# Step table of the software pipeline, per-layer weight loading on the sync queue, and an early activation at the head of the scalar program

A Trainium2 kernel in raw Bass, reviewed for correctness before it was run.

## The reference

~~~python
import numpy as np
import jax
import jax.numpy as jnp
def _softmax(x, axis=-1):
    return jax.nn.softmax(x, axis=axis)
def _gelu(x):
    return jax.nn.gelu(x, approximate=True)
def _silu(x):
    return jax.nn.silu(x)
def _sigmoid(x):
    return jax.nn.sigmoid(x)
def _layernorm(x, axis=-1, eps=1e-05):
    m = jnp.mean(x, axis=axis, keepdims=True)
    v = jnp.var(x, axis=axis, keepdims=True)
    return (x - m) / jnp.sqrt(v + eps)
def _scatter_add(tgt, idx, src, axis=0):
    return tgt.at[idx].add(src)
def _segment_sum(src, seg, n):
    return jax.ops.segment_sum(src, seg, n)
kernel_name = 'mk_gnn_resnorm_d2_gnn_r8_ee3a6b'
def setup_inputs(seed: int=0):
    np.random.seed(seed)
    _w = jnp.asarray
    def _rec_inputs():
        import jax
        import jax.numpy as jnp
        _gk = jax.random.key(seed)
        x = -0.0002117 + 1 * jax.random.normal(jax.random.fold_in(_gk, 1), (6250, 512), jnp.float32)
        src = jax.random.randint(jax.random.fold_in(_gk, 2), (100000,), 0, 6250, jnp.int32)
        dst = jax.random.randint(jax.random.fold_in(_gk, 3), (100000,), 0, 6250, jnp.int32)
        _o = jnp.argsort(dst, stable=True)
        src = src[_o]
        dst = dst[_o]
        return (x, src, dst)
    x, src, dst = _rec_inputs()
    def _L0_gnn_setup():
        import jax, jax.numpy as jnp
        import numpy as np
        N_NODES = 6250
        N_EDGES = 18750
        D_IN = 512
        D_OUT = 512
        LN_EPS = 1e-05
        key = jax.random.key(seed)
        k_x, k_e, k_ws, k_wn = jax.random.split(key, 4)
        x = jax.random.normal(k_x, (N_NODES, D_IN), dtype=jnp.float32)
        edge_index = jax.random.randint(k_e, (2, N_EDGES), 0, N_NODES, dtype=jnp.int64)
        scale = 1.0 / np.sqrt(D_IN)
        w_self = jax.random.normal(k_ws, (D_OUT, D_IN), dtype=jnp.float32) * scale
        w_neigh = jax.random.normal(k_wn, (D_OUT, D_IN), dtype=jnp.float32) * scale
        bias = jnp.zeros((D_OUT,), dtype=jnp.float32)
        gamma = jnp.ones((D_OUT,), dtype=jnp.float32)
        beta = jnp.zeros((D_OUT,), dtype=jnp.float32)
        return {'x': x, 'edge_index': edge_index, 'w_self': w_self, 'w_neigh': w_neigh, 'bias': bias, 'gamma': gamma, 'beta': beta}
    _L0_gnn_all = _L0_gnn_setup()
    _L0_gnn_in = {k: v for k, v in _L0_gnn_all.items() if k in ('w_self', 'w_neigh', 'bias', 'gamma', 'beta')}
    del _L0_gnn_all
    def _L1_gnn_setup():
        import jax, jax.numpy as jnp
        import numpy as np
        N_NODES = 6250
        N_EDGES = 187500
        D = 512
        LN_EPS = 1e-05
        def _layer_norm(x, gamma, beta):
            mu = jnp.mean(x, axis=-1, keepdims=True)
            var = jnp.mean(jnp.square(x - mu), axis=-1, keepdims=True)
            return (x - mu) * jax.lax.rsqrt(var + LN_EPS) * gamma + beta
        key = jax.random.key(seed)
        ks = jax.random.split(key, 8)
        scale = 1.0 / np.sqrt(D)
        return {'node_feature': jax.random.normal(ks[0], (N_NODES, D), dtype=jnp.float32), 'edge_index': jax.random.randint(ks[1], (2, N_EDGES), 0, N_NODES, dtype=jnp.int32), 'W_l': jax.random.uniform(ks[2], (D, D), jnp.float32, -scale, scale), 'b_l': jnp.zeros((D,), jnp.float32), 'W_r': jax.random.uniform(ks[3], (D, D), jnp.float32, -scale, scale), 'gamma': jnp.ones((D,), jnp.float32), 'beta': jnp.zeros((D,), jnp.float32)}
    _L1_gnn_all = _L1_gnn_setup()
    _L1_gnn_in = {k: v for k, v in _L1_gnn_all.items() if k in ('W_l', 'b_l', 'W_r', 'gamma', 'beta')}
    del _L1_gnn_all
    return {'x': x, 'src': src, 'dst': dst, 'L0_gnn_w_self': _L0_gnn_in['w_self'], 'L0_gnn_w_neigh': _L0_gnn_in['w_neigh'], 'L0_gnn_bias': _L0_gnn_in['bias'], 'L0_gnn_gamma': _L0_gnn_in['gamma'], 'L0_gnn_beta': _L0_gnn_in['beta'], 'L1_gnn_W_l': _L1_gnn_in['W_l'], 'L1_gnn_b_l': _L1_gnn_in['b_l'], 'L1_gnn_W_r': _L1_gnn_in['W_r'], 'L1_gnn_gamma': _L1_gnn_in['gamma'], 'L1_gnn_beta': _L1_gnn_in['beta']}
def reference(x, src, dst, L0_gnn_w_self, L0_gnn_w_neigh, L0_gnn_bias, L0_gnn_gamma, L0_gnn_beta, L1_gnn_W_l, L1_gnn_b_l, L1_gnn_W_r, L1_gnn_gamma, L1_gnn_beta):
    import jax
    import jax.numpy as jnp
    def _L0_gnn_ref(x, edge_index, w_self, w_neigh, bias, gamma, beta):
        import jax, jax.numpy as jnp
        import numpy as np
        N_NODES = 6250
        N_EDGES = 18750
        D_IN = 512
        D_OUT = 512
        LN_EPS = 1e-05
        n = x.shape[0]
        s, d = (edge_index[0], edge_index[1])
        agg = jax.ops.segment_sum(x[s], d, num_segments=n)
        cnt = jax.ops.segment_sum(jnp.ones(s.shape[0], x.dtype), d, num_segments=n)
        agg = agg / jnp.maximum(cnt, 1.0)[:, None]
        h = x @ w_self.T + agg @ w_neigh.T + bias
        mu = jnp.mean(h, axis=-1, keepdims=True)
        var = jnp.mean(jnp.square(h - mu), axis=-1, keepdims=True)
        hn = (h - mu) * jax.lax.rsqrt(var + LN_EPS) * gamma + beta
        return jax.nn.relu(hn)
    def _L1_gnn_ref(node_feature, edge_index, W_l, b_l, W_r, gamma, beta):
        import jax, jax.numpy as jnp
        import numpy as np
        N_NODES = 6250
        N_EDGES = 187500
        D = 512
        LN_EPS = 1e-05
        def _layer_norm(x, gamma, beta):
            mu = jnp.mean(x, axis=-1, keepdims=True)
            var = jnp.mean(jnp.square(x - mu), axis=-1, keepdims=True)
            return (x - mu) * jax.lax.rsqrt(var + LN_EPS) * gamma + beta
        n = node_feature.shape[0]
        residual = node_feature
        h = _layer_norm(node_feature, gamma, beta)
        src, dst = (edge_index[0], edge_index[1])
        summed = jax.ops.segment_sum(h[src], dst, num_segments=n)
        cnt = jax.ops.segment_sum(jnp.ones((src.shape[0],), h.dtype), dst, num_segments=n)
        mean = summed / jnp.maximum(cnt, 1.0)[:, None]
        out = mean @ W_l.T + b_l + h @ W_r.T
        out = jax.nn.relu(out)
        return out + residual
    edge_index = jnp.stack([src, dst])
    x = _layernorm(x + _L0_gnn_ref(x, edge_index, L0_gnn_w_self, L0_gnn_w_neigh, L0_gnn_bias, L0_gnn_gamma, L0_gnn_beta), axis=-1)
    x = _layernorm(x + _L1_gnn_ref(x, edge_index, L1_gnn_W_l, L1_gnn_b_l, L1_gnn_W_r, L1_gnn_gamma, L1_gnn_beta), axis=-1)
    return x
_drawn_inputs = setup_inputs
def setup_inputs(seed=0):
    import zlib
    import numpy as np
    out = dict(_drawn_inputs(seed))
    spreads = {'L0_gnn_bias': (0.0, 0.1),
     'L0_gnn_gamma': (1.0, 0.2),
     'L0_gnn_beta': (0.0, 0.1),
     'L1_gnn_b_l': (0.0, 0.1),
     'L1_gnn_gamma': (1.0, 0.2),
     'L1_gnn_beta': (0.0, 0.289)}
    factors = {}
    for name, (base, spread) in spreads.items():
        noise = np.random.default_rng([zlib.crc32(name.encode()), seed]).standard_normal(out[name].shape)
        drawn = base * np.exp(spread * noise) if base else spread * noise
        out[name] = jnp.asarray(drawn.astype(out[name].dtype))
    for name, factor in factors.items():
        out[name] = (out[name] * factor).astype(out[name].dtype)
    return out
~~~

## The kernel before

This version passed the check below.

~~~python
from contextlib import ExitStack
import concourse.bass as bass
from concourse import mybir
F32 = mybir.dt.float32
F32R = mybir.dt.float32r
I32 = mybir.dt.int32
ALU = mybir.AluOpType
ACT = mybir.ActivationFunctionType
AX_X = mybir.AxisListType.X
N, E, D = 6250, 100000, 512
EPS = 1e-5
PN = 125
NT = N // PN
MAIN = 16
TAIL = MAIN
CH = MAIN + 1
CAP = CH * 128
GROUP = 4
GROUPS = MAIN // GROUP
KC = D // 128
WHOLE = (1, 3, 4, TAIL)
SPLIT = tuple(c for c in range(CH) if c not in WHOLE)
NS = len(SPLIT)
PARTS = 8
ER = E // 125
GT = E // 125
HI = 64
FAR = 1.0e6
DX = D + 2
C_ID, C_IOTA, C_THR, C_TRI, C_ONE = 0, 128, 256, 384, 512
C_THRC, C_BASE, C_DUMP = 640, 641, 641 + NT
C_EPS = C_DUMP + 1
C_ALL = C_EPS + 1
def constants(np):
    c = np.zeros((128, C_ALL), np.float32)
    p = np.arange(128)
    c[:, C_ID:C_ID + 128] = np.eye(128)
    c[:, C_IOTA:C_IOTA + 128] = p
    thr = np.where(p < HI, PN * p, PN * (p - HI + 1))
    c[:, C_THR:C_THR + 128] = thr
    c[:, C_TRI:C_TRI + 128] = p[None, :] < p[:, None]
    c[:, C_ONE:C_ONE + 128] = 1.0
    c[:, C_THRC] = thr
    c[:, C_BASE:C_BASE + NT] = PN * np.arange(NT)
    c[:, C_DUMP] = N + p
    c[:, C_EPS] = EPS
    return c
def wait(eng, sem, value):
    if not isinstance(value, int) or value > 0:
        eng.wait_ge(sem, value)
def hold(eng, sem, value, tick):
    wait(eng, sem, value)
    if not isinstance(value, int):
        eng.sem_inc(tick, 1)
C_OWNT, C_OWNC, C_OWN = 0, 3, 5
C_RC, C_MEAN, C_MEANT, C_MEANC, C_MEANP = 5, 6, 8, 11, 12
C_HB, C_HG, C_DEV0, C_HA, C_U, C_HS, C_DEV1, C_SHIFT, C_X1, C_H1 = 3, 4, 5, 7, 8, 9, 10, 12, 13, 15
def over_periods(eng, period):
    period(0, 0, 0, -1, True, False, False)
    period(1, 1, 0, 0, True, True, False)
    with eng.Fori(1, NT // 2) as i:
        period(2 * i, 0, i, i - 1, True, True, True)
        period(2 * i + 1, 1, i, i, True, True, True)
    period(NT, 0, NT // 2, NT // 2 - 1, False, True, True)
    period(NT + 1, 1, NT // 2, NT // 2, False, False, True)
def last_in_slot(n, i):
    if i >= PARTS:
        return n * MAIN + SPLIT[i - PARTS] + 1
    last = max(q for q in range(NS) if q % PARTS == i)
    return (n - 1) * MAIN + SPLIT[last] + 1
def build(nc, x, src, dst, wT, vecs, consts, out, h1, x1, sums):
    with ExitStack() as ctx:
        def sb(name, shape, dt=F32):
            return ctx.enter_context(nc.sbuf_tensor(name, shape, dt))
        def pb(name, shape, dt=F32):
            return ctx.enter_context(nc.psum_tensor(name, shape, dt))
        def sem(name):
            return ctx.enter_context(nc.semaphore(name))
        cst = sb("cst", [128, C_ALL])
        w = sb("w", [128, 2, 2, KC, D])
        vec = sb("vec", [128, 6, D])
        ident = cst[:, C_ID:C_ID + 128]
        iota = cst[:, C_IOTA:C_IOTA + 128]
        ones = cst[:, C_ONE:C_ONE + 128]
        rows = sb("rows", [128, CH, D])
        scratch = rows[:, :, :].rearrange("p c d -> p (c d)")
        dall = sb("dall", [125, ER + 1], I32)
        dallf = scratch[0:125, 0:ER + 1]
        before = sb("before", [125, 128])
        rowf = sb("rowf", [128, 1])
        rowi = sb("rowi", [128, 1], I32)
        drow = sb("drow", [128, ER], I32)
        fallf = scratch[0:125, 3072:3072 + ER]
        drowf, drowl = scratch[:, 1024:1024 + ER], scratch[:, 2048:2048 + ER]
        below = sb("below", [128, 1])
        far = sb("far", [128, 1])
        startc = sb("startc", [128, 1])
        falls = sb("falls", [125, 1])
        startr = sb("startr", [1, NT])
        starti = sb("starti", [1, NT + 2], I32)
        length = sb("length", [1, NT])
        tails = sb("tails", [1, NT], I32)
        tailf = sb("tailf", [1, 2, 2 * NT])
        landed = sb("landed", [1, 2 * NT], I32)
        longest = sb("longest", [1, 1])
        flags = sb("flags", [1, 3])
        flagi = sb("flagi", [1, 1], I32)
        base = sb("base", [128, NT])
        wsrc = sb("wsrc", [128, (NT + 2) * CH], I32)
        wdst = sb("wdst", [128, (NT + 2) * CH], I32)
        idx = sb("idx", [128, 2, CH], I32)
        key = sb("key", [128, 2, CH])
        hot = sb("hot", [128, CH, 128], F32R)
        high = sb("high", [128, PARTS, D], F32R)
        low = sb("low", [128, PARTS, D], F32R)
        ones2 = sb("ones2", [128, 2], F32R)
        xs = sb("xs", [128, 2, D])
        xr = sb("xr", [128, 2, D])
        xT = sb("xT", [128, 2, KC, 128])
        agg = sb("agg", [128, 2, D])
        aT = sb("aT", [128, 2, KC, 128])
        ext = sb("ext", [125, DX])
        cntm = sb("cntm", [128, 2])
        rcnt = sb("rcnt", [128, 2])
        rcall = sb("rcall", [128, NT])
        hb = sb("hb", [128, D])
        hg = sb("hg", [128, D])
        ha = sb("ha", [128, D])
        u = sb("u", [128, D])
        hs = sb("hs", [128, D])
        squares = sb("squares", [128, D])
        xr2 = sb("xr2", [128, 2, D])
        total = sb("total", [128, 2])
        nmean = sb("nmean", [128, 2])
        spread = sb("spread", [128, 2])
        sd = sb("sd", [128, 2])
        rstd = sb("rstd", [128, 2])
        shift = sb("shift", [128, 1])
        var1 = sb("var1", [128, 1])
        sd1 = sb("sd1", [128, 1])
        rstd1 = sb("rstd1", [128, 1])
        scale1 = sb("scale1", [128, 1])
        x1o = sb("x1o", [128, 2, D])
        h1o = sb("h1o", [128, 2, D])
        gi = sb("gi", [125, 2], I32)
        gf = sb("gf", [125, 1])
        grow = sb("grow", [125, DX])
        gold = sb("gold", [125, DX])
        same = sb("same", [125, 125])
        mask = sb("mask", [125, 125])
        rank = sb("rank", [125, 3])
        gto = sb("gto", [125, 1], I32)
        psA = pb("psA", [128, 2, D])
        psC = pb("psC", [128, 2, D])
        psX = pb("psX", [128, KC, 128])
        psT = pb("psT", [128, KC, 128])
        psH = pb("psH", [128, 2, D])
        s_const, s_w, s_vec, s_dall = sem("s_const"), sem("s_w"), sem("s_vec"), sem("s_dall")
        s_starti, s_landed, s_pad, s_drow, s_tick, s_link = sem("s_starti"), sem("s_landed"), sem("s_pad"), sem("s_drow"), sem("s_tick"), sem("s_link")
        s_before, s_rowi, s_startc, s_falls, s_flagr, s_flag = [sem("s_" + n) for n in ("before", "rowi", "startc", "falls", "flagr", "flag")]
        s_pcount, s_pstart, s_pfalls, s_pflag = [sem("s_p" + n) for n in ("count", "start", "falls", "flag")]
        s_win = [sem(f"s_win{k}") for k in range(2)]
        s_idx = sem("s_idx")
        s_desc = sem("s_desc")
        s_row = [sem(f"s_row{c}") for c in range(CH)]
        s_used = sem("s_used")
        s_high, s_low = sem("s_high"), sem("s_low")
        s_key, s_hot = sem("s_key"), sem("s_hot")
        s_xs = [sem(f"s_xs{k}") for k in range(2)]
        s_xt, s_xT = sem("s_xt"), sem("s_xT")
        s_cnt, s_rc, s_rca = sem("s_cnt"), sem("s_rc"), sem("s_rca")
        s_agg, s_at, s_aT = sem("s_agg"), sem("s_at"), sem("s_aT")
        s_ext, s_extu = sem("s_ext"), sem("s_extu")
        s_h = sem("s_h")
        s_hb, s_hg, s_ha, s_u, s_hs, s_x1, s_h1, s_xr2 = [sem("s_" + n) for n in ("hb", "hg", "ha", "u", "hs", "x1", "h1", "xr2")]
        s_nmean, s_spread, s_sd, s_rstd = [[sem(f"s_{n}_{b}") for b in range(2)] for n in ("nmean", "spread", "sd", "rstd")]
        s_shift, s_var1, s_sd1, s_rstd1, s_scale1 = [sem("s_" + n) for n in ("shift", "var1", "sd1", "rstd1", "scale1")]
        s_stx = [sem(f"s_stx{k}") for k in range(2)]
        s_sth = [sem(f"s_sth{k}") for k in range(2)]
        s_base, s_extz, s_zero, s_gi, s_gr, s_gf, s_gd, s_same, s_gs, s_gnew, s_gto, s_gout, s_gone = [
            sem("s_" + n) for n in ("base", "extz", "zero", "gi", "gr", "gf", "gd", "same", "gs", "gnew", "gto", "gout", "gone")]
        s_gstep = sem("s_gstep")
        block = ctx.enter_context(nc.Block())
        table = [x, h1]
        T = NT
        @block.sync
        def _(sp):
            sp.dma_start(cst[:, :], consts).then_inc(s_const, 16)
            sp.dma_start(dall[:, 0:ER], dst.rearrange("(p e) -> p e", p=125)).then_inc(s_dall, 16)
            sp.wait_ge(s_pad, 1)
            with nc.allow_non_contiguous_dma(reason="one column of the next row's first edges"):
                sp.dma_start(dall[0:124, ER:ER + 1],
                             dst.rearrange("(p e) -> p e", p=125)[1:125, 0:1]).then_inc(s_dall, 16)
            def load_window(t, k, j):
                hold(sp, s_win[k], 64 * j, s_tick)
                at = sp.value_load(starti[0:1, bass.ds(t, 1)], min_val=0, max_val=E - CAP)
                for column, edges in ((wsrc, src), (wdst, dst)):
                    sp.dma_start(column[:, bass.ds(t * CH, MAIN)],
                                 edges[bass.ds(at, MAIN * 128)].rearrange("(p c) -> p c", c=MAIN)).then_inc(s_win[k], 16)
                    sp.dma_start(column[:, bass.ds(t * CH + TAIL, 1)],
                                 edges[bass.ds(at + MAIN * 128, 128)].rearrange("(p c) -> p c", c=1)).then_inc(s_win[k], 16)
            sp.wait_ge(s_starti, 1)
            load_window(0, 0, 0)
            load_window(1, 1, 0)
            sp.dma_start(w[:, :, :, :, :].rearrange("p l s c d -> p (l s c d)"), wT).then_inc(s_w, 16)
            sp.dma_start(vec[:, :, :], vecs.rearrange("p (v d) -> p v d", v=6)).then_inc(s_vec, 16)
            sp.wait_ge(s_flag, 1)
            flag = sp.value_load(flagi[0:1, 0:1], min_val=0, max_val=1)
            for L in range(2):
                def load_rows(t, k, j):
                    hold(sp, s_u, t + L * T - 1, s_tick)
                    hold(sp, s_xt, t + L * T - 1, s_tick)
                    sp.dma_start(xs[0:PN, k, :], table[L][bass.ds(t * PN, PN), :]).then_inc(s_xs[k], 16)
                    if L == 1:
                        sp.dma_start(xr[0:PN, k, :], x1[bass.ds(t * PN, PN), :]).then_inc(s_xs[k], 16)
                def tile(t, k, j):
                    if L == 0:
                        load_window(t + 2, k, j + 1)
                    load_rows(t, k, j)
                    with sp.If(flag):
                        hold(sp, s_extu, t + L * T, s_tick)
                        sp.dma_start(ext[:, :], sums[bass.ds(t * PN, PN), :]).then_inc(s_ext, 16)
                def store(t, k, j):
                    hold(sp, s_x1, t + L * T + 1, s_tick)
                    sp.dma_start((x1 if L == 0 else out)[bass.ds(t * PN, PN), :], x1o[0:PN, k, :]).then_inc(s_stx[k], 16)
                    if L == 0:
                        hold(sp, s_h1, t + 1, s_tick)
                        sp.dma_start(h1[bass.ds(t * PN, PN), :], h1o[0:PN, k, :]).then_inc(s_sth[k], 16)
                if L == 1:
                    for k in range(2):
                        sp.wait_ge(s_sth[k], 16 * (NT // 2))
                        sp.wait_ge(s_stx[k], 16 * (NT // 2))
                with sp.If(flag):
                    if L == 0:
                        sp.wait_ge(s_extz, 1)
                    else:
                        sp.wait_ge(s_ext, 16 * NT)
                        sp.wait_ge(s_extz, 2)
                    with sp.Fori(0, NT + 1) as i:
                        sp.dma_start(sums[bass.ds(i * PN, PN), :], ext[:, :]).then_inc(s_zero, 16)
                        hold(sp, s_zero, 16 * (i + 1 + L * (NT + 1)), s_tick)
                    with sp.Fori(0, GT) as g:
                        sp.dma_start(gi[:, 0:1], src[bass.ds(g * 125, 125)].rearrange("(p c) -> p c", c=1)).then_inc(s_gi, 16)
                        sp.dma_start(gi[:, 1:2], dst[bass.ds(g * 125, 125)].rearrange("(p c) -> p c", c=1)).then_inc(s_gi, 16)
                        hold(sp, s_gone, g + L * GT + 1, s_tick)
                tile(0, 0, 0)
                tile(1, 1, 0)
                with sp.Fori(1, NT // 2) as i:
                    tile(2 * i, 0, i)
                    store(2 * i - 2, 0, i - 1)
                    tile(2 * i + 1, 1, i)
                    store(2 * i - 1, 1, i - 1)
                store(NT - 2, 0, NT // 2 - 1)
                store(NT - 1, 1, NT // 2 - 1)
            for k in range(2):
                sp.wait_ge(s_stx[k], 16 * NT)
                sp.wait_ge(s_win[k], 64 * (NT // 2 + 1))
        @block.gpsimd
        def _(pool):
            pool.memset(dall[:, ER:ER + 1], 1 << 20).then_inc(s_pad, 1)
            hold(pool, s_rowi, 1, s_tick)
            pool.indirect_dma_start(drow[:, :], None, dst.rearrange("(p e) -> p e", p=125),
                                    bass.IndirectOffsetOnAxis(ap=rowi[:, 0:1], axis=0)).then_inc(s_drow, 16)
            hold(pool, s_flag, 1, s_tick)
            flag = pool.value_load(flagi[0:1, 0:1], min_val=0, max_val=1)
            for L in range(2):
                with pool.If(flag):
                    if L == 1:
                        for k in range(2):
                            hold(pool, s_sth[k], 16 * (NT // 2), s_tick)
                    hold(pool, s_zero, 16 * (NT + 1) * (L + 1), s_tick)
                    with pool.Fori(0, GT) as g:
                        n = g + L * GT
                        hold(pool, s_gi, 32 * (n + 1), s_tick)
                        pool.indirect_dma_start(grow[:, 0:D], None, table[L],
                                                bass.IndirectOffsetOnAxis(ap=gi[:, 0:1], axis=0)).then_inc(s_gr, 16)
                        pool.indirect_dma_start(gold[:, :], None, sums,
                                                bass.IndirectOffsetOnAxis(ap=gi[:, 1:2], axis=0)).then_inc(s_gr, 16)
                        hold(pool, s_gnew, n + 1, s_tick)
                        hold(pool, s_gto, n + 1, s_tick)
                        pool.indirect_dma_start(sums, bass.IndirectOffsetOnAxis(ap=gto[:, 0:1], axis=0),
                                                gold[:, :], None).then_inc(s_gout, 16)
                        hold(pool, s_gout, 16 * (n + 1), s_tick)
                        pool.sem_inc(s_gone, 1)
                def gather(k, c):
                    pool.indirect_dma_start(rows[:, c, :], None, table[L],
                                            bass.IndirectOffsetOnAxis(ap=idx[:, k, c:c + 1], axis=0),
                                            engine_sem=s_desc).then_inc(s_row[c], 16)
                def tile(t, k, j):
                    if L == 0:
                        hold(pool, s_win[k], 64 * (j + 1), s_tick)
                    hold(pool, s_desc, (t + L * T - 1) * CH, s_tick)
                    pool.tensor_copy(idx[:, k, :], wsrc[:, bass.ds(t * CH, CH)]).then_inc(s_idx, 1)
                    hold(pool, s_idx, t + L * T + 1, s_tick)
                    if L == 1 and isinstance(t, int) and t == 0:
                        for b in range(2):
                            hold(pool, s_sth[b], 16 * (NT // 2), s_tick)
                    hold(pool, s_landed, 1, s_tick)
                    tail = pool.value_load(tails[0:1, bass.ds(t, 1)], min_val=0, max_val=1)
                    for c in range(MAIN):
                        if c == MAIN - 1:
                            hold(pool, s_used, (t + L * T) * MAIN, s_tick)
                            with pool.If(tail):
                                gather(k, TAIL)
                            with pool.Else():
                                pool.sem_inc(s_desc, 1)
                        if c in SPLIT:
                            hold(pool, s_low, (t + L * T - 1) * NS + SPLIT.index(c) + 1, s_tick)
                        else:
                            hold(pool, s_used, (t + L * T - 1) * MAIN + c + 1, s_tick)
                        gather(k, c)
                tile(0, 0, 0)
                tile(1, 1, 0)
                with pool.Fori(1, NT // 2) as i:
                    tile(2 * i, 0, i)
                    tile(2 * i + 1, 1, i)
        @block.tensor
        def _(pe):
            pe.wait_ge(s_const, 16)
            pe.wait_ge(s_before, 1)
            pe.matmul(psT[:, 0, 0:1], before[:, :], ones[0:125, 0:1], start=True, stop=True).then_inc(s_pcount, 1)
            pe.wait_ge(s_falls, 1)
            pe.matmul(psT[0:1, 0, 0:1], falls[:, :], ones[0:125, 0:1], start=True, stop=True).then_inc(s_pfalls, 1)
            pe.wait_ge(s_startc, 1)
            pe.matmul(psA[0:1, 0, 0:128], startc[:, :], ident, start=True, stop=True).then_inc(s_pstart, 1)
            pe.wait_ge(s_flagr, 1)
            pe.matmul(psX[:, 0, 0:1], ones[0:1, :], flags[:, 2:3], start=True, stop=True).then_inc(s_pflag, 1)
            pe.wait_ge(s_flag, 1)
            flag = pe.value_load(flagi[0:1, 0:1], min_val=0, max_val=1)
            pe.wait_ge(s_base, 1)
            for L in range(2):
                with pe.If(flag):
                    with pe.Fori(0, GT) as g:
                        n = g + L * GT
                        pe.wait_ge(s_gf, n + 1)
                        pe.matmul(psT[0:125, 0, 0:125], gf[:, 0:1].to_broadcast([125, 125]), ident[0:125, 0:125],
                                  start=True, stop=True).then_inc(s_gd, 1)
                        pe.wait_ge(s_same, n + 1)
                        pe.wait_ge(s_gr, 32 * (n + 1))
                        pe.matmul(psX[0:125, 0, 0:2], same[:, :], grow[:, D:DX], start=True, stop=True)
                        pe.matmul(psA[0:125, 0, :], same[:, :], grow[:, 0:D], start=True, stop=True).then_inc(s_gs, 1)
                def visit(t, k, c):
                    n = t + L * T
                    if c == 0:
                        wait(pe, s_agg, n - 1)
                        if L == 0:
                            wait(pe, s_cnt, n - 1)
                    pe.wait_ge(s_hot, n * GROUPS + c // GROUP + 1)
                    if c in SPLIT:
                        pe.wait_ge(s_low, n * NS + SPLIT.index(c) + 1)
                    else:
                        pe.wait_ge(s_row[c], 16 * (n + 1))
                    first, last = c == 0, c == MAIN - 1
                    if last:
                        pe.wait_ge(s_landed, 1)
                        tail = pe.value_load(tails[0:1, bass.ds(t, 1)], min_val=0, max_val=1)
                        with pe.If(tail):
                            pe.wait_ge(s_row[TAIL], pe.value_load(landed[0:1, bass.ds(n, 1)], min_val=16, max_val=32 * NT))
                            if L == 0:
                                pe.matmul(psC[0:PN, k, 0:2], hot[:, TAIL, 0:PN], ones2[:, :], start=False, stop=False)
                            pe.matmul(psA[0:PN, k, :], hot[:, TAIL, 0:PN].bitcast(F32), rows[:, TAIL, :],
                                      start=False, stop=False)
                    if L == 0:
                        pe.matmul(psC[0:PN, k, 0:2], hot[:, c, 0:PN], ones2[:, :], start=first, stop=last)
                    if last:
                        with pe.If(flag):
                            pe.wait_ge(s_ext, 16 * (n + 1))
                            if L == 0:
                                pe.matmul(psC[0:PN, k, 0:2], ident[0:PN, 0:PN], ext[:, D:DX],
                                          start=False, stop=False, skip_group_check=True)
                            pe.matmul(psA[0:PN, k, :], ident[0:PN, 0:PN], ext[:, 0:D], start=False, stop=False,
                                      skip_group_check=True).then_inc(s_extu, 1)
                    if c in SPLIT:
                        b = SPLIT.index(c) % PARTS
                        pe.matmul(psA[0:PN, k, :], hot[:, c, 0:PN], high[:, b, :], start=first, stop=False)
                        pe.matmul(psA[0:PN, k, :], hot[:, c, 0:PN], low[:, b, :], start=False,
                                  stop=last).then_inc(s_used, 1)
                    else:
                        pe.matmul(psA[0:PN, k, :], hot[:, c, 0:PN].bitcast(F32), rows[:, c, :], start=first,
                                  stop=last).then_inc(s_used, 1)
                def product(n, k, source, s, q):
                    m = pe.matmul(psH[0:PN, k, :], source[:, k, q, 0:PN], w[:, L, s, q, :],
                                  start=(s == 0 and q == 0), stop=(s == 1 and q == KC - 1))
                    if s == 1 and q == KC - 1:
                        m.then_inc(s_h, 1)
                def dense_step(t, k, j, c):
                    n = t + L * T
                    if c == C_OWNT:
                        pe.wait_ge(s_xs[k], 16 * (j + 1) if L == 0 else 16 * (NT // 2) + 32 * (j + 1))
                        wait(pe, s_xT, n)
                        for q in range(KC):
                            m = pe.transpose(psX[:, q, 0:PN], xs[0:PN, k, q * 128:(q + 1) * 128], ident[0:PN, 0:PN])
                        m.then_inc(s_xt, 1)
                    if c == C_MEANT:
                        pe.wait_ge(s_agg, n + 1)
                        wait(pe, s_aT, n)
                        for q in range(KC):
                            m = pe.transpose(psT[:, q, 0:PN], agg[0:PN, k, q * 128:(q + 1) * 128], ident[0:PN, 0:PN])
                        m.then_inc(s_at, 1)
                    if C_OWN <= c < C_OWN + KC:
                        if c == C_OWN:
                            pe.wait_ge(s_w, 16)
                            pe.wait_ge(s_xT, n + 1)
                            wait(pe, s_hb if L == 0 else s_ha, n - 1)
                        product(n, k, xT, 0, c - C_OWN)
                    if C_MEANP <= c < C_MEANP + KC:
                        if c == C_MEANP:
                            pe.wait_ge(s_aT, n + 1)
                        product(n, k, aT, 1, c - C_MEANP)
                def period(t, k, j, jp, chunks, dense, norms):
                    for c in range(MAIN):
                        if chunks:
                            visit(t, k, c)
                        if dense:
                            dense_step(t - 1, 1 - k, jp, c)
                over_periods(pe, period)
        @block.scalar
        def _(act):
            act.wait_ge(s_const, 16)
            eps = cst[0:PN, C_EPS:C_EPS + 1]
            for L in range(2):
                def split(t, k, c):
                    n, i = t + L * T, SPLIT.index(c)
                    act.wait_ge(s_row[c], 16 * (n + 1))
                    wait(act, s_used, last_in_slot(n, i))
                    act.activation(high[:, i % PARTS, :], rows[:, c, :], ACT.Copy).then_inc(s_high, 1)
                def dense_step(t, k, c):
                    n = t + L * T
                    if c == C_OWNC:
                        act.wait_ge(s_xt, n + 1)
                        act.activation(xT[:, k, :, 0:PN], psX[:, :, 0:PN], ACT.Copy).then_inc(s_xT, 1)
                    if c == C_MEAN:
                        act.wait_ge(s_used, MAIN * (n + 1))
                        act.wait_ge(s_rc, n + 1)
                        act.activation(agg[0:PN, k, :], psA[0:PN, k, :], ACT.Copy,
                                       scale=rcnt[0:PN, k:k + 1]).then_inc(s_agg, 1)
                    if c == C_MEANC:
                        act.wait_ge(s_at, n + 1)
                        act.activation(aT[:, k, :, 0:PN], psT[:, :, 0:PN], ACT.Copy).then_inc(s_aT, 1)
                def deviation(n, b, rows_sb):
                    act.wait_ge(s_nmean[b], n + 1)
                    act.activation(squares[0:PN, :], rows_sb, ACT.Square, bias=nmean[0:PN, b:b + 1],
                                   accum_out=spread[0:PN, b:b + 1]).then_inc(s_spread[b], 1)
                    act.wait_ge(s_spread[b], n + 1)
                    act.activation(sd[0:PN, b:b + 1], spread[0:PN, b:b + 1], ACT.Sqrt, bias=eps,
                                   scale=1.0 / D).then_inc(s_sd[b], 1)
                def norm_step(t, k, j, c):
                    n = t + L * T
                    if c == C_DEV0 and L == 0:
                        deviation(n, 0, hb[0:PN, :])
                    if c == 0 and L == 1:
                        act.wait_ge(s_xs[k], 16 * (NT // 2) + 32 * (j + 1))
                        wait(act, s_u, n - 1)
                        act.activation(xr2[0:PN, k, :], xr[0:PN, k, :], ACT.Copy, scale=2.0).then_inc(s_xr2, 1)
                    if c == C_DEV1:
                        deviation(n, 1, u[0:PN, :])
                    if c == C_X1:
                        act.wait_ge(s_shift, n + 1)
                        wait(act, s_stx[k], 16 * (j + L * (NT // 2)))
                        act.activation(x1o[0:PN, k, :], u[0:PN, :], ACT.Identity, bias=shift[0:PN, :],
                                       scale=rstd[0:PN, 1:2]).then_inc(s_x1, 1)
                        if L == 0:
                            act.wait_ge(s_var1, n + 1)
                            act.activation(sd1[0:PN, :], var1[0:PN, :], ACT.Sqrt, bias=eps, scale=1.0 / D).then_inc(s_sd1, 1)
                def period(t, k, j, jp, chunks, dense, norms):
                    for c in range(MAIN):
                        if chunks and c in SPLIT:
                            split(t, k, c)
                        if dense:
                            dense_step(t - 1, 1 - k, c)
                        if norms and chunks:
                            norm_step(t - 2, k, j - 1, c)
                    for c in range(MAIN):
                        if norms and not chunks:
                            norm_step(t - 2, k, j - 1, c)
                over_periods(act, period)
        @block.vector
        def _(v):
            linked = [0]
            def link(ins):
                linked[0] += 1
                ins.then_inc(s_link, 1)
                v.wait_ge(s_link, linked[0])
            link(v.memset(grow[:, D:DX], 1.0))
            link(v.memset(starti[:, :], 0))
            v.wait_ge(s_const, 16)
            link(v.tensor_copy(ones2[:, :], ones[:, 0:2]))
            v.wait_ge(s_dall, 32)
            link(v.tensor_copy(dallf[:, :], dall[:, :]))
            v.tensor_scalar(before[:, :], cst[0:125, C_THR:C_THR + 128], dallf[:, ER - 1:ER], None,
                            ALU.is_gt).then_inc(s_before, 1)
            v.wait_ge(s_pcount, 1)
            link(v.tensor_scalar(rowf[:, :], psT[:, 0, 0:1], 124.0, None, ALU.min))
            v.tensor_copy(rowi[:, :], rowf[:, :]).then_inc(s_rowi, 1)
            link(v.tensor_tensor(fallf[:, :], dallf[:, 0:ER], dallf[:, 1:ER + 1], ALU.is_gt))
            v.tensor_reduce(falls[:, :], fallf[:, :], AX_X, ALU.add).then_inc(s_falls, 1)
            v.wait_ge(s_drow, 16)
            link(v.tensor_copy(drowf[:, :], drow[:, :]))
            link(v.tensor_scalar(drowl[:, :], drowf[:, :], cst[:, C_THRC:C_THRC + 1], None, ALU.is_lt))
            link(v.tensor_reduce(below[:, :], drowl[:, :], AX_X, ALU.add))
            v.scalar_tensor_tensor(out=startc[:, :], in0=rowf[:, :], scalar=float(ER), in1=below[:, :],
                                   op0=ALU.mult, op1=ALU.add).then_inc(s_startc, 1)
            v.wait_ge(s_pstart, 1)
            link(v.tensor_scalar(startr[:, :], psA[0:1, 0, 0:NT], float(E - CAP), None, ALU.min))
            v.tensor_copy(starti[:, 0:NT], startr[:, :]).then_inc(s_starti, 1)
            link(v.tensor_tensor(length[:, :], psA[0:1, 0, HI:HI + NT], startr[:, :], ALU.subtract))
            link(v.tensor_scalar(tails[:, :], length[:, :], MAIN * 128 + 0.5, None, ALU.is_gt))
            link(v.tensor_reduce(longest[:, :], length[:, :], AX_X, ALU.max))
            v.wait_ge(s_pfalls, 1)
            link(v.tensor_scalar(flags[:, 0:1], psT[0:1, 0, 0:1], 0.5, None, ALU.is_gt))
            link(v.tensor_scalar(flags[:, 1:2], longest[:, :], CAP + 0.5, None, ALU.is_gt))
            v.tensor_tensor(flags[:, 2:3], flags[:, 0:1], flags[:, 1:2], ALU.max).then_inc(s_flagr, 1)
            v.wait_ge(s_flagr, 1)
            v.tensor_copy(flagi[:, :], flags[:, 2:3]).then_inc(s_flag, 1)
            v.wait_ge(s_pflag, 1)
            link(v.tensor_scalar(far[:, :], psX[:, 0, 0:1], FAR, None, ALU.mult))
            v.tensor_scalar(base[:, :], cst[:, C_BASE:C_BASE + NT], far[:, 0:1], None, ALU.add).then_inc(s_base, 1)
            for L in range(2):
                link(v.tensor_scalar(tailf[:, 0, L * NT:(L + 1) * NT], tails[:, :], 16.0, None, ALU.mult))
            span, b = 1, 0
            while span < 2 * NT:
                link(v.tensor_copy(tailf[:, 1 - b, 0:span], tailf[:, b, 0:span]))
                link(v.tensor_tensor(tailf[:, 1 - b, span:], tailf[:, b, span:], tailf[:, b, 0:2 * NT - span], ALU.add))
                span, b = 2 * span, 1 - b
            v.tensor_copy(landed[:, :], tailf[:, b, :]).then_inc(s_landed, 1)
            v.wait_ge(s_base, 1)
            v.wait_ge(s_flag, 1)
            flag = v.value_load(flagi[0:1, 0:1], min_val=0, max_val=1)
            def general(L):
                v.memset(ext[:, :], 0.0).then_inc(s_extz, 1)
                with v.Fori(0, GT) as g:
                    n = g + L * GT
                    v.wait_ge(s_gi, 32 * (n + 1))
                    v.tensor_copy(gf[:, :], gi[:, 1:2]).then_inc(s_gf, 1)
                    v.wait_ge(s_gd, n + 1)
                    v.tensor_scalar(same[:, :], psT[0:125, 0, 0:125], gf[:, 0:1], None, ALU.is_equal).then_inc(s_same, 1)
                    v.wait_ge(s_same, n + 1)
                    v.tensor_tensor(mask[:, :], same[:, :], cst[0:125, C_TRI:C_TRI + 125], ALU.mult).then_inc(s_gstep, 1)
                    v.wait_ge(s_gstep, 5 * n + 1)
                    v.tensor_reduce(rank[:, 0:1], mask[:, :], AX_X, ALU.max).then_inc(s_gstep, 1)
                    v.tensor_tensor(rank[:, 1:2], cst[0:125, C_DUMP:C_DUMP + 1], gf[:, :], ALU.subtract).then_inc(s_gstep, 1)
                    v.wait_ge(s_gstep, 5 * n + 3)
                    v.tensor_tensor(rank[:, 2:3], rank[:, 0:1], rank[:, 1:2], ALU.mult).then_inc(s_gstep, 1)
                    v.wait_ge(s_gstep, 5 * n + 4)
                    v.tensor_tensor(gto[:, :], rank[:, 2:3], gf[:, :], ALU.add).then_inc(s_gto, 1)
                    v.wait_ge(s_gs, n + 1)
                    v.tensor_tensor(gold[:, D:DX], gold[:, D:DX], psX[0:125, 0, 0:2], ALU.add).then_inc(s_gstep, 1)
                    v.wait_ge(s_gstep, 5 * n + 5)
                    v.tensor_tensor(gold[:, 0:D], gold[:, 0:D], psA[0:125, 0, :], ALU.add).then_inc(s_gnew, 1)
            for L in range(2):
                if L == 1:
                    v.wait_ge(s_used, MAIN * NT)
                with v.If(flag):
                    if L == 1:
                        v.wait_ge(s_extu, NT)
                    general(L)
                def keys(t, k, j):
                    n = t + L * T
                    if L == 0:
                        v.wait_ge(s_win[k], 64 * (j + 1))
                    wait(v, s_hot, (n - 1) * GROUPS)
                    v.tensor_tensor(key[:, k, :], wdst[:, bass.ds(t * CH, CH)],
                                    base[:, bass.ds(t, 1)].to_broadcast([128, CH]), ALU.subtract).then_inc(s_key, 1)
                    v.wait_ge(s_key, n + 1)
                def one_hots(t, k, g):
                    n = t + L * T
                    first, end = g * GROUP, CH if g == GROUPS - 1 else (g + 1) * GROUP
                    wait(v, s_used, (n - 1) * MAIN + (g + 1) * GROUP)
                    shape = [128, end - first, 128]
                    v.tensor_tensor(hot[:, first:end, :], cst[:, None, C_IOTA:C_IOTA + 128].to_broadcast(shape),
                                    key[:, k, first:end, None].to_broadcast(shape), ALU.is_equal).then_inc(s_hot, 1)
                def minus_mean(n, b, s_in):
                    v.wait_ge(s_in, n + 1)
                    wait(v, s_sd[b], n)
                    v.tensor_scalar(nmean[0:PN, b:b + 1], total[0:PN, b:b + 1], -1.0 / D, None,
                                    ALU.mult).then_inc(s_nmean[b], 1)
                def inverse(n, b):
                    v.wait_ge(s_sd[b], n + 1)
                    v.reciprocal(rstd[0:PN, b:b + 1], sd[0:PN, b:b + 1]).then_inc(s_rstd[b], 1)
                    v.wait_ge(s_rstd[b], n + 1)
                def split(t, k, c):
                    n, i = t + L * T, SPLIT.index(c)
                    v.wait_ge(s_high, n * NS + i + 1)
                    v.tensor_tensor(low[:, i % PARTS, :], rows[:, c, :], high[:, i % PARTS, :].bitcast(F32),
                                    ALU.subtract).then_inc(s_low, 1)
                def dense_step(t, k, c):
                    n = t + L * T
                    if c == C_RC:
                        wait(v, s_agg, n - 1)
                        if L == 0:
                            v.wait_ge(s_used, MAIN * (n + 1))
                            v.tensor_scalar(cntm[0:PN, k:k + 1], psC[0:PN, k, 0:1], 1.0, None, ALU.max).then_inc(s_cnt, 1)
                            v.wait_ge(s_cnt, n + 1)
                            v.reciprocal(rcnt[0:PN, k:k + 1], cntm[0:PN, k:k + 1]).then_inc(s_rc, 1)
                            v.wait_ge(s_rc, n + 1)
                            v.tensor_scalar(rcall[0:PN, bass.ds(t, 1)], rcnt[0:PN, k:k + 1], 1.0, None,
                                            ALU.mult).then_inc(s_rca, 1)
                        else:
                            v.wait_ge(s_rca, NT)
                            v.tensor_scalar(rcnt[0:PN, k:k + 1], rcall[0:PN, bass.ds(t, 1)], 1.0, None,
                                            ALU.mult).then_inc(s_rc, 1)
                def norm_step(t, k, j, c):
                    n = t + L * T
                    if L == 0:
                        if c == C_HB:
                            v.wait_ge(s_vec, 16)
                            v.wait_ge(s_h, n + 1)
                            wait(v, s_hg, n)
                            hold(v, s_sd[0], n, s_tick)
                            v.tensor_tensor_reduce(hb[0:PN, :], psH[0:PN, k, :], vec[0:PN, 0, :], 1.0, 0.0,
                                                   ALU.add, ALU.add, total[0:PN, 0:1]).then_inc(s_hb, 1)
                            minus_mean(n, 0, s_hb)
                        if c == C_HG:
                            v.wait_ge(s_nmean[0], n + 1)
                            v.scalar_tensor_tensor(out=hg[0:PN, :], in0=hb[0:PN, :], scalar=nmean[0:PN, 0:1],
                                                   in1=vec[0:PN, 1, :], op0=ALU.add, op1=ALU.mult).then_inc(s_hg, 1)
                        if c == C_HA:
                            inverse(n, 0)
                            v.wait_ge(s_hg, n + 1)
                            v.scalar_tensor_tensor(out=ha[0:PN, :], in0=hg[0:PN, :], scalar=rstd[0:PN, 0:1],
                                                   in1=vec[0:PN, 2, :], op0=ALU.mult, op1=ALU.add).then_inc(s_ha, 1)
                    elif c == C_HA:
                        v.wait_ge(s_h, n + 1)
                        v.tensor_tensor(ha[0:PN, :], psH[0:PN, k, :], vec[0:PN, 5, :], ALU.add).then_inc(s_ha, 1)
                    if c == C_U:
                        v.wait_ge(s_ha, n + 1)
                        wait(v, s_x1, n)
                        if L == 1:
                            v.wait_ge(s_xr2, n + 1 - T)
                        v.scalar_tensor_tensor(out=u[0:PN, :], in0=ha[0:PN, :], scalar=0.0,
                                               in1=xs[0:PN, k, :] if L == 0 else xr2[0:PN, k, :],
                                               op0=ALU.max, op1=ALU.add, accum_out=total[0:PN, 1:2]).then_inc(s_u, 1)
                        minus_mean(n, 1, s_u)
                    if c == C_HS and L == 0:
                        v.wait_ge(s_nmean[1], n + 1)
                        v.scalar_tensor_tensor(out=hs[0:PN, :], in0=u[0:PN, :], scalar=nmean[0:PN, 1:2],
                                               in1=vec[0:PN, 3, :], op0=ALU.add, op1=ALU.mult).then_inc(s_hs, 1)
                    if c == C_SHIFT:
                        wait(v, s_x1, n)
                        inverse(n, 1)
                        v.tensor_tensor(shift[0:PN, :], nmean[0:PN, 1:2], rstd[0:PN, 1:2], ALU.mult).then_inc(s_shift, 1)
                        if L == 0:
                            wait(v, s_sd1, n)
                            v.tensor_scalar(var1[0:PN, :], spread[0:PN, 1:2], rstd[0:PN, 1:2], rstd[0:PN, 1:2],
                                            ALU.mult, ALU.mult).then_inc(s_var1, 1)
                    if c == C_H1 and L == 0:
                        v.wait_ge(s_sd1, n + 1)
                        v.reciprocal(rstd1[0:PN, :], sd1[0:PN, :]).then_inc(s_rstd1, 1)
                        v.wait_ge(s_rstd1, n + 1)
                        v.tensor_tensor(scale1[0:PN, :], rstd1[0:PN, :], rstd[0:PN, 1:2], ALU.mult).then_inc(s_scale1, 1)
                        v.wait_ge(s_scale1, n + 1)
                        v.wait_ge(s_hs, n + 1)
                        wait(v, s_sth[k], 16 * j)
                        v.scalar_tensor_tensor(out=h1o[0:PN, k, :], in0=hs[0:PN, :], scalar=scale1[0:PN, :],
                                               in1=vec[0:PN, 4, :], op0=ALU.mult, op1=ALU.add).then_inc(s_h1, 1)
                def period(t, k, j, jp, chunks, dense, norms):
                    if chunks:
                        keys(t, k, j)
                    for c in range(MAIN):
                        if chunks:
                            if c % GROUP == 0:
                                one_hots(t, k, c // GROUP)
                            if c in SPLIT:
                                split(t, k, c)
                        if dense:
                            dense_step(t - 1, 1 - k, c)
                        if norms and chunks:
                            norm_step(t - 2, k, j - 1, c)
                    for c in range(MAIN):
                        if norms and not chunks:
                            norm_step(t - 2, k, j - 1, c)
                over_periods(v, period)
def kernel(x, src, dst, L0_gnn_w_self, L0_gnn_w_neigh, L0_gnn_bias, L0_gnn_gamma, L0_gnn_beta,
           L1_gnn_W_l, L1_gnn_b_l, L1_gnn_W_r, L1_gnn_gamma, L1_gnn_beta):
    import numpy as np
    import concourse.bacc as bacc
    from concourse.bass_utils import run_bass_kernel_spmd
    w = np.stack([np.asarray(a) for a in (L0_gnn_w_self, L0_gnn_w_neigh, L1_gnn_W_r, L1_gnn_W_l)])
    w = w.reshape(2, 2, D, KC, 128).transpose(4, 0, 1, 3, 2)
    vecs = np.stack([np.asarray(a) for a in (L0_gnn_bias, L0_gnn_gamma, L0_gnn_beta, L1_gnn_gamma, L1_gnn_beta,
                                             L1_gnn_b_l)])
    arrays = {
        "x": np.ascontiguousarray(x), "src": np.ascontiguousarray(src), "dst": np.ascontiguousarray(dst),
        "wT": np.ascontiguousarray(w.reshape(128, 4 * KC * D)),
        "vecs": np.ascontiguousarray(np.broadcast_to(vecs.reshape(1, 6 * D), (128, 6 * D))),
        "consts": constants(np),
    }
    nc = bacc.Bacc("TRN2", target_bir_lowering=False, num_devices=1)
    ins = [nc.dram_tensor(n, a.shape, mybir.dt.from_np(a.dtype), kind="ExternalInput").ap() for n, a in arrays.items()]
    out = nc.dram_tensor("out", (N, D), F32, kind="ExternalOutput").ap()
    h1 = nc.dram_tensor("h1", (N, D), F32, kind="Internal").ap()
    x1 = nc.dram_tensor("x1", (N, D), F32, kind="Internal").ap()
    sums = nc.dram_tensor("sums", (N + PN, DX), F32, kind="Internal").ap()
    build(nc, *ins, out, h1, x1, sums)
    r = run_bass_kernel_spmd(nc, [arrays], core_ids=[0])
    return r.results[0]["out"]
~~~

## The change

The change re-times the three-stage pipeline. Copying the mean, transposing it and evacuating the transpose each move one chunk step later, the shift computation moves one step earlier, and the x1 output moves one step later, so that engines wait less on one another. The weight load is split per layer and put off until the first gathered chunk has been consumed, so it no longer competes with the windows and first gathers. A small `Sqrt` activation at the start of the scalar program brings the activation table in early.

~~~diff
--- before.py
+++ after.py
@@ -52,10 +52,10 @@
     wait(eng, sem, value)
     if not isinstance(value, int):
         eng.sem_inc(tick, 1)
 C_OWNT, C_OWNC, C_OWN = 0, 3, 5
-C_RC, C_MEAN, C_MEANT, C_MEANC, C_MEANP = 5, 6, 8, 11, 12
-C_HB, C_HG, C_DEV0, C_HA, C_U, C_HS, C_DEV1, C_SHIFT, C_X1, C_H1 = 3, 4, 5, 7, 8, 9, 10, 12, 13, 15
+C_RC, C_MEAN, C_MEANT, C_MEANC, C_MEANP = 5, 7, 9, 12, 12
+C_HB, C_HG, C_DEV0, C_HA, C_U, C_HS, C_DEV1, C_SHIFT, C_X1, C_H1 = 3, 4, 5, 7, 8, 9, 10, 11, 14, 15
 def over_periods(eng, period):
     period(0, 0, 0, -1, True, False, False)
     period(1, 1, 0, 0, True, True, False)
     with eng.Fori(1, NT // 2) as i:
@@ -88,8 +88,9 @@
         dallf = scratch[0:125, 0:ER + 1]
         before = sb("before", [125, 128])
         rowf = sb("rowf", [128, 1])
         rowi = sb("rowi", [128, 1], I32)
+        warm = sb("warm", [PN, 1])
         drow = sb("drow", [128, ER], I32)
         fallf = scratch[0:125, 3072:3072 + ER]
         drowf, drowl = scratch[:, 1024:1024 + ER], scratch[:, 2048:2048 + ER]
         below = sb("below", [128, 1])
@@ -154,9 +155,9 @@
         psC = pb("psC", [128, 2, D])
         psX = pb("psX", [128, KC, 128])
         psT = pb("psT", [128, KC, 128])
         psH = pb("psH", [128, 2, D])
-        s_const, s_w, s_vec, s_dall = sem("s_const"), sem("s_w"), sem("s_vec"), sem("s_dall")
+        s_const, s_vec, s_dall, s_w = sem("s_const"), sem("s_vec"), sem("s_dall"), [sem(f"s_w{L}") for L in range(2)]
         s_starti, s_landed, s_pad, s_drow, s_tick, s_link = sem("s_starti"), sem("s_landed"), sem("s_pad"), sem("s_drow"), sem("s_tick"), sem("s_link")
         s_before, s_rowi, s_startc, s_falls, s_flagr, s_flag = [sem("s_" + n) for n in ("before", "rowi", "startc", "falls", "flagr", "flag")]
         s_pcount, s_pstart, s_pfalls, s_pflag = [sem("s_p" + n) for n in ("count", "start", "falls", "flag")]
         s_win = [sem(f"s_win{k}") for k in range(2)]
@@ -201,10 +202,14 @@
                                  edges[bass.ds(at + MAIN * 128, 128)].rearrange("(p c) -> p c", c=1)).then_inc(s_win[k], 16)
             sp.wait_ge(s_starti, 1)
             load_window(0, 0, 0)
             load_window(1, 1, 0)
-            sp.dma_start(w[:, :, :, :, :].rearrange("p l s c d -> p (l s c d)"), wT).then_inc(s_w, 16)
-            sp.dma_start(vec[:, :, :], vecs.rearrange("p (v d) -> p v d", v=6)).then_inc(s_vec, 16)
+            def load_weights(L):
+                sp.wait_ge(s_used, 1 if L == 0 else MAIN + 1)
+                sp.dma_start(w[:, L, :, :, :].rearrange("p s c d -> p (s c d)"),
+                             wT[:, L * 2 * KC * D:(L + 1) * 2 * KC * D]).then_inc(s_w[L], 16)
+                if L == 0:
+                    sp.dma_start(vec[:, :, :], vecs.rearrange("p (v d) -> p v d", v=6)).then_inc(s_vec, 16)
             sp.wait_ge(s_flag, 1)
             flag = sp.value_load(flagi[0:1, 0:1], min_val=0, max_val=1)
             for L in range(2):
                 def load_rows(t, k, j):
@@ -243,9 +248,13 @@
                         sp.dma_start(gi[:, 0:1], src[bass.ds(g * 125, 125)].rearrange("(p c) -> p c", c=1)).then_inc(s_gi, 16)
                         sp.dma_start(gi[:, 1:2], dst[bass.ds(g * 125, 125)].rearrange("(p c) -> p c", c=1)).then_inc(s_gi, 16)
                         hold(sp, s_gone, g + L * GT + 1, s_tick)
                 tile(0, 0, 0)
+                if L == 0:
+                    load_weights(0)
                 tile(1, 1, 0)
+                if L == 0:
+                    load_weights(1)
                 with sp.Fori(1, NT // 2) as i:
                     tile(2 * i, 0, i)
                     store(2 * i - 2, 0, i - 1)
                     tile(2 * i + 1, 1, i)
@@ -398,9 +407,9 @@
                             m = pe.transpose(psT[:, q, 0:PN], agg[0:PN, k, q * 128:(q + 1) * 128], ident[0:PN, 0:PN])
                         m.then_inc(s_at, 1)
                     if C_OWN <= c < C_OWN + KC:
                         if c == C_OWN:
-                            pe.wait_ge(s_w, 16)
+                            pe.wait_ge(s_w[L], 16)
                             pe.wait_ge(s_xT, n + 1)
                             wait(pe, s_hb if L == 0 else s_ha, n - 1)
                         product(n, k, xT, 0, c - C_OWN)
                     if C_MEANP <= c < C_MEANP + KC:
@@ -417,8 +426,9 @@
         @block.scalar
         def _(act):
             act.wait_ge(s_const, 16)
             eps = cst[0:PN, C_EPS:C_EPS + 1]
+            act.activation(warm[:, :], eps, ACT.Sqrt)
             for L in range(2):
                 def split(t, k, c):
                     n, i = t + L * T, SPLIT.index(c)
                     act.wait_ge(s_row[c], 16 * (n + 1))
~~~

## The check

The check is the build for the chip, then a run in the instruction-level simulator with its race detector on. The run must end, and the outputs must be finite and agree with the reference within bounds. The ways it can end:

A. it passes
B. a data race: two accesses to the same memory (SBUF, PSUM or DRAM) that nothing orders, a PSUM bank conflict among them
C. a semaphore race: a wait that different increments can meet, or an increment or clear that is not ordered with a wait and can change what the wait sees
D. deadlock or hang: instructions wait on each other for ever, whether the build finds the cycle, the simulator stops, or the run times out
E. NaN or inf turns up in an output or on the way
F. wrong values: finite, but they differ from the reference by more than the check allows
G. a read of memory that was never written or still holds another tile's data, or an access out of bounds
H. the build refuses the kernel: no space, an operand or instruction that the hardware rules do not allow, or a check of the builder such as low-precision accumulation
I. the chip stops the program with an error

## The review, before the run

**Late weight loads (possible hang).** `load_weights(0)` waits `s_used >= 1` after `tile(0, 0, 0)`.
- That count comes from PE `visit(0, 0, 0)`. It needs `s_hot`, `s_low` and row 0, which rest on windows 0 and 1, both issued earlier on SP.
- Period 0 has no dense step, so PE needs no weights yet.

`load_weights(1)` waits `MAIN + 1 = 17`, which is PE's visit of chunk 0 of tile 1.
- In period 1 `visit` precedes `dense_step`, so count 17 comes before PE's wait on `s_w[0]` at step 5. The DMA behind `s_w[0]` is already issued by then.
- Pool's tile 1 uses window 1. Tiles 2 and 3 use windows loaded by `tile(0)` and `tile(1)`, before SP blocks.
- `tile(1)` has `s_u` and `s_xt` targets of 0, which are skipped.
- On the general path it waits `s_extu >= 1`, from tile 0 in period 0.

No cycle.

**Weights as data.** `wT` is laid out (128, layer, side, KC, D). Columns `L * 2 * KC * D` onward, 4096 wide, therefore match `w[:, L]`. Each half has its own semaphore, one increment of 16, and `pe.wait_ge(s_w[L], 16)` before its first product. The halves are disjoint, so loading layer 1 during layer 0 products is safe. `vec` is still guarded by `s_vec` at `C_HB`, first in period 2.

**New step table.** Each cross-engine dependency was checked as producer step to consumer step.
- Own path: PE transpose 0, ACT copy 3, PE product 5.
- Mean path: DVE `C_RC` 5, ACT `C_MEAN` 7, PE `C_MEANT` 9, ACT `C_MEANC` 12, PE `C_MEANP` 12.
- Norm path: DVE 3, ACT 5, DVE 7 and 8, ACT 10, DVE `C_SHIFT` 11, ACT `C_X1` 14, DVE `C_H1` 15.

Only `C_MEANC` and `C_MEANP` share a step. ACT at 12 first does `split(12)`, which waits for row 12 and `s_used >= 16n + 3`. It then waits `s_at` from PE step 9. Neither needs PE's dense step 12. `C_MEANP + KC` is 16, so all four products still run.

DVE `split(11)` waits for ACT `split(11)`, which follows ACT's deviation at 10, so `s_sd[1]` is met at 11. DVE `split(15)` needs ACT step 15, after `C_X1` at 14. The drain periods without chunks keep this order.

**Reuse of buffers.**
- `psT`: `wait(pe, s_aT, n)` holds the next transpose until the copy is done.
- `agg`, `aT`: `s_at` orders ACT's rewrite after PE's earlier reads.
- `psA`: chunk 0 waits `s_agg >= n - 1`.
- `rcnt`: `C_RC` waits `s_agg >= n - 1`.
- `u`, `shift`, `rstd[:, 1]`: `wait(v, s_x1, n)` covers the later X1.
- `spread[:, 1]`: `var1` reads it after `s_sd[1]`; the next deviation follows the next `s_nmean[1]`, later in DVE order.
- `sd1`: unchanged handshake through `s_var1` and `s_sd1`.

**PSUM.** Moving transposes to step 9 interleaves them differently with open groups in `psA` and `psH`, but `psT` is its own bank. The Trainium skill's PSUM page limits a start's clearing to the bank written, so those sums survive. All eight banks are allocated as before.

**Warm activation.** It reads `cst` after `s_const` and takes sqrt of 1e-5, which is finite. Nothing else reads or writes `warm`, so its write needs no semaphore. It adds 4 bytes per partition to roughly 194 KB, inside the usable 208 KiB of the skill's SBUF page. Semaphores number about 99 of the 256 on the core, of which some are reserved.

**Numerics.** Operations and accumulation order within each bank are unchanged.

**Least trusted place.** `act.activation(warm[:, :], eps, ACT.Sqrt)` is the only non-Copy activation that relies on the default bias. If the builder did not accept that default, the build would refuse. A zero default is the ordinary case. After that comes SP blocking on `s_used >= 17`, traced above.

Chances: A 92%, B 2%, C 1%, D 2%, E 0.5%, F 0.5%, G 0.5%, H 1%, I 0.5%.

Forecast: A

## The result

The version passed the check.

## Why

The pass settles that the build accepted the kernel and that the run ended with correct outputs and no race reported. The reasons below are read from the code. Every slip named is not run.

**SP now blocks on PE progress.** `load_weights(L)` begins with `sp.wait_ge(s_used, 1 if L == 0 else MAIN + 1)`.
- Count 1 is PE's `visit(0, 0, 0)`. It needs window 0 and the first gather, and window 0 is issued before SP reaches the wait.
- Count 17 is `visit(1, 1, 0)`. In period 1 the `visit` call precedes `dense_step`, so it comes before PE's `pe.wait_ge(s_w[L], 16)` at step 5. SP issues the layer 0 DMA before it waits for 17.
- SP's next work, `tile(2)`, supplies `xs` for tile 2. PE first asks for it in period 3, in `C_OWNT` after that period's first visit, at count 49. A target of 50 would have hung: PE waits for `s_xs[0]` while SP, earlier in its own program, waits for a later visit. On the general path the bound is tighter: `tile(2)` also supplies `ext`, and PE waits for it in `visit(2, 0, 15)`, before count 48.

Position matters on the general path. PE runs its `with pe.If(flag)` loop before period 0, and that loop needs the `gi` loads. SP issues these before `tile(0, 0, 0)`. Had `load_weights(0)` stayed at the old spot, before the flag is read, SP would wait for a visit that PE reaches only after those loads.

**One semaphore per weight half.** Count 17 does not depend on the layer 0 weights, so both DMAs can be in flight together. The Trainium skill's "DMA: Bandwidth & Descriptors" warns that two in-flight DMAs sharing a semaphore can satisfy a wait with mixed increments. A shared `s_w` waited at 16 would have had that fault. `s_w[L]` receives one increment of 16 and is waited at 16.

**Slices.** `wT[:, L * 2 * KC * D:(L + 1) * 2 * KC * D]` takes 4096 of 8192 columns. This matches the host layout with layer outermost after the partition, so `w[:, L]` gets its own weights.

**The step table.** Two bounds need a check.
- `C_MEANP` stays at 12, and 12 + `KC` is 16, exactly `MAIN`. Moving it to 13 with its neighbours would drop the fourth product, so `s_h` would never be incremented and the vector engine's wait on `s_h` would never be met.
- A vector step that feeds a scalar step must not stand behind a `split` that ACT reaches only after that scalar step. `C_RC` is 5 and `C_MEAN` is 7. With `C_MEAN` at 4, ACT's dense step 4 stands before its `split(5)`, and the vector engine's `split(5)` stands before its dense step 5. ACT would wait for `s_rc`, and the vector engine for the `s_high` of ACT's `split(5)`. The same rule holds for `C_SHIFT` 11 before `C_X1` 14.

`C_MEANC` and `C_MEANP` share step 12. ACT needs PE's transpose from step 9 and, for `split(12)`, a count of `s_used` that PE reached at chunk 2. PE waits for `s_aT`, so there is no cycle.

**Buffers in flight.** The guards named here count tiles, not steps. `wait(pe, s_aT, n)` protects `psT`, `wait(pe, s_agg, n - 1)` protects `psA`, and `wait(v, s_x1, n)` protects `u` and `shift`. The moves made here leave them intact.

**The warm activation.** It follows `act.wait_ge(s_const, 16)`, reads a finite 1e-5 and writes a tensor that nobody reads.

**Not settled.** `dst` is sorted by the input code, so the general path runs only if a window is too long. No output shows which path ran. Nothing shows whether the change saves time.

## On a chip

The pass leaves open whether the new step spacing, the late weight loads and the early `Sqrt` shorten a run on a chip. It also leaves open how the general path behaves there if the input never set `flag`. This rests on the code; no timing and no chip run is shown.

## The review in hindsight

The forecast was right. The deciding step was the trace of `load_weights(1)`: "In period 1 `visit` precedes `dense_step`, so count 17 comes before PE's wait on `s_w[0]` at step 5." Together with the statement that period 0 has no dense step, it covers both new waits of SP on `s_used`. Listing each producer and consumer step, and noting that `C_MEANP + KC` is 16, closed the table.

The place named as least trusted, the default bias of the `warm` activation, was accepted by the build.

Two small gaps remain. On the general path the review checked `s_extu` but not the accumulation loop that PE runs before period 0; SP's `gi` loads stand before the new wait, which closes it. It also recorded separate weight semaphores without saying why they are needed, although both loads can be in flight at once. Its statement that the first count rests on windows 0 and 1 is loose: tile 0 uses window 0 only.

## What to carry to other kernels

When a load is put off until another engine reports progress, find what the issuing queue supplies next and check that the awaited count comes before anyone needs it, on every branch. When one load becomes two that can overlap and each is waited for on its own, give each its own completion semaphore. When steps of a software pipeline are renumbered, check that the last step plus its length still fits the loop and that no engine waits on a step its partner reaches only after a later step of its own.
